# A change to a kernel

A Trainium2 kernel in Tile. Each change is traced through the code before it is run; then its result is given, and at the end why.

## The inputs

From the reference program:

~~~python
kernel_name = 'mk_adj_preln_d2_adj_256_6af9d3'
~~~

The reference program's inputs, by name, type and shape:

~~~text
x: float32 [128, 128, 256]
adj: float32 [128, 128, 128]
L0_gnn_weight: float32 [256, 256]
L0_gnn_bias: float32 [256]
L1_gnn_fc_w: float32 [256, 2048]
L1_gnn_fc_b: float32 [2048]
L1_gnn_q_w: float32 [256, 1]
L1_gnn_q_b: float32 [1]
L1_gnn_k_w: float32 [256, 1]
L1_gnn_k_b: float32 [1]
L1_gnn_fp_w: float32 [2048, 256]
L1_gnn_fp_b: float32 [256]
~~~

## The kernel

This version passes the check below.

~~~python
from contextlib import ExitStack
import concourse.bass as bass
import concourse.tile as tile
from concourse import mybir
from concourse.bass import ts
from concourse.masks import make_identity
from concourse._compat import with_exitstack
FP = mybir.dt.float32
AF = mybir.ActivationFunctionType
ALU = mybir.AluOpType
AX = mybir.AxisListType
PSUM = bass.MemoryType.PSUM
P = 128
D = 256
NC = D // P
H = 8
HD = H * D
GB = 4
Q = 32
NB = P // Q
NEG = -1000000000.0
EPS = 1e-5
@with_exitstack
def gnn_then_gat_kernel(
    ctx: ExitStack,
    tc: tile.TileContext,
    x: bass.AP,
    adj: bass.AP,
    w0: bass.AP,
    b0: bass.AP,
    fc_w: bass.AP,
    fc_b: bass.AP,
    q_w: bass.AP,
    q_b: bass.AP,
    k_w: bass.AP,
    k_b: bass.AP,
    fp_w: bass.AP,
    fp_b: bass.AP,
    out: bass.AP,
):
    nc = tc.nc
    NG = x.shape[0] // GB
    const = ctx.enter_context(tc.tile_pool(name="const", bufs=1))
    io = ctx.enter_context(tc.tile_pool(name="io", bufs=2))
    ident = const.tile([P, P], FP, name="ident")
    make_identity(nc, ident)
    eps = const.tile([P, 1], FP, name="eps")
    nc.vector.memset(eps, EPS)
    gp = ctx.enter_context(tc.tile_pool(name="group", bufs=2))
    at = ctx.enter_context(tc.tile_pool(name="attention", bufs=2))
    small = ctx.enter_context(tc.tile_pool(name="small", bufs=3))
    ps_m = ctx.enter_context(tc.tile_pool(name="ps_m", bufs=6, space=PSUM))
    ps_o = ctx.enter_context(tc.tile_pool(name="ps_o", bufs=1, space=PSUM))
    def load(g):
        xg = io.tile([P, GB, D], FP, name="xg", tag="xg")
        nc.sync.dma_start(xg, x[ts(g, GB)].rearrange("b n d -> n b d"))
        ag = io.tile([P, GB, P], FP, name="ag", tag="ag")
        nc.sync.dma_start(ag, adj[ts(g, GB)].rearrange("b n m -> n b m"))
        return xg, ag
    def load_blocks(s):
        s["agB"] = pool["un"].tile([P, GB, NB, Q], FP, name="agB", tag="agB", bufs=1)
        for j in range(NB):
            nc.sync.dma_start(
                s["agB"][ts(j, Q)],
                adj[ts(s["g"], GB), :, ts(j, Q)].rearrange("b (i r) c -> r b i c", r=Q),
            )
    first = load(0)
    w0_sb = const.tile([P, NC, D], FP, name="w0_sb")
    nc.sync.dma_start(w0_sb, w0.rearrange("(c p) o -> p c o", p=P))
    b0_bc = const.tile([P, D], FP, name="b0_bc")
    nc.sync.dma_start(b0_bc, b0.partition_broadcast(P))
    fpb_j = const.tile([P, D], FP, name="fpb_j")
    wts = const.tile([P, 7, H, P], FP, name="wts")
    wt = [wts[:, m] for m in range(7)]
    wqk = const.tile([P, NC, Q], FP, name="wqk")
    wqk_p = const.tile([P, NC, Q], FP, name="wqk_p")
    nc.gpsimd.memset(wqk_p, 0.0)
    mq = const.tile([P, 1], FP, name="mq")
    mk = const.tile([P, 1], FP, name="mk")
    lb = const.tile([P, 1], FP, name="lb")
    rb = const.tile([P, 1], FP, name="rb")
    heads = const.tile([P, H], FP, name="heads")
    setup = ExitStack()
    sp = setup.enter_context(tc.tile_pool(name="setup", bufs=1))
    turning = ExitStack()
    tp_ = turning.enter_context(tc.tile_pool(name="turning", bufs=1, side="right"))
    NK = HD // P
    ROWS = NK + 2 * NC
    rows_in = sp.tile([ROWS, P], FP, name="rows_in")
    nc.sync.dma_start(rows_in[0:NK], fc_b.rearrange("(k p) -> k p", p=P))
    nc.sync.dma_start(rows_in[NK : NK + NC], q_w.rearrange("(c p) o -> c (p o)", p=P))
    nc.sync.dma_start(rows_in[NK + NC : ROWS], k_w.rearrange("(c p) o -> c (p o)", p=P))
    fcw = tp_.tile([P, NC, HD], FP, name="fcw")
    for c in range(NC):
        nc.sync.dma_start(fcw[:, c], fc_w[ts(c, P)])
    fpw = sp.tile([P, NK, D], FP, name="fpw")
    qkb = sp.tile([P, 2], FP, name="qkb")
    def more_loads():
        nc.sync.dma_start(fpw, fp_w.rearrange("(k p) o -> p k o", p=P))
        nc.sync.dma_start(qkb[:, 0:1], q_b.partition_broadcast(P))
        nc.sync.dma_start(qkb[:, 1:2], k_b.partition_broadcast(P))
        for c in range(NC):
            nc.sync.dma_start(
                fpb_j.rearrange("p (j c q) -> p c j q", c=NC, q=Q)[:, c],
                fp_b.rearrange("(c j q) -> c j q", j=NB, q=Q)[c].partition_broadcast(P),
            )
    fcwT = sp.tile([P, NK, D], FP, name="fcwT")
    cols = sp.tile([P, ROWS], FP, name="cols")
    ones = sp.tile([P, P], FP, name="ones")
    nc.gpsimd.memset(ones, 1.0)
    fcb_qk = sp.tile([P, NC, NB, Q], FP, name="fcb_qk")
    nc.gpsimd.memset(fcb_qk, 0.0)
    def setup_rows():
        cp = ps_m.tile([P, ROWS], FP, name="cp", tag="m")
        nc.tensor.transpose(cp, rows_in, ident[0:ROWS, 0:ROWS])
        nc.vector.tensor_copy(cols, cp)
        for two in range(2):
            for c in range(NC):
                nc.gpsimd.tensor_tensor(
                    fcb_qk[:, c, :, two * H : two * H + H],
                    cols[:, 0:NK].rearrange("p (h c) -> p c h", c=NC)[:, c]
                    .unsqueeze(1)
                    .to_broadcast([P, NB, H]),
                    cols[:, NK + two * NC + c : NK + two * NC + c + 1]
                    .unsqueeze(2)
                    .to_broadcast([P, NB, H]),
                    ALU.mult,
                )
        rows = sp.tile([P, Q], FP, name="rows")
        nc.vector.tensor_reduce(
            rows, ident.rearrange("p (g r) -> p r g", r=Q), AX.X, ALU.add
        )
        nc.vector.tensor_reduce(mq, rows[:, 0:H], AX.X, ALU.add)
        nc.vector.tensor_reduce(mk, rows[:, H : 2 * H], AX.X, ALU.add)
        nc.vector.tensor_tensor(heads, rows[:, 0:H], rows[:, H : 2 * H], ALU.add)
    def setup_turn(c):
        for k4 in range(NK // 4):
            tp = ps_m.tile([P, 4, P], FP, name="tp", tag="m")
            for kk in range(4):
                nc.tensor.transpose(tp[:, kk, :], fcw[:, c, ts(4 * k4 + kk, P)], ident)
            copy = nc.vector.tensor_copy if k4 % 2 else nc.scalar.copy
            copy(
                fcwT[:, ts(k4, 4)].rearrange("p k (j c q) -> p k j c q", c=NC, q=Q)[:, :, :, c],
                tp.rearrange("p k (j q) -> p k j q", q=Q),
            )
    def setup_wqk(c):
        qk_cols = cols[:, NK:ROWS].rearrange("p (two c) -> p c two", two=2)
        wp = ps_m.tile([P, H, 2], FP, name="wp", tag="m")
        for h in range(H):
            for kk in range(NC):
                nc.tensor.matmul(
                    wp[:, h, :],
                    lhsT=fcwT[:, NC * h + kk, ts(c, P)],
                    rhs=qk_cols[:, kk, :],
                    start=(kk == 0),
                    stop=(kk == NC - 1),
                )
        nc.vector.tensor_copy(
            wqk_p[:, c, 0 : 2 * H].rearrange("p (two h) -> p two h", two=2),
            wp.rearrange("p h two -> p two h"),
        )
    def setup_wqk_order():
        for j in range(NB):
            for c in range(NC):
                n = 2 * (j % 2) + c
                nc.vector.tensor_copy(wqk[ts(j, Q), c], wqk_p[ts(n, Q), j // 2])
    def setup_weights(h, c, on_dve):
        to = (slice(0, 5, 4), slice(1, 3))
        mp = ps_m.tile([P, D], FP, name="mp", tag="m")
        for kk in range(NC):
            nc.tensor.matmul(
                mp,
                lhsT=fcwT[:, NC * h + kk, ts(c, P)],
                rhs=fpw[:, NC * h + kk, :],
                start=(kk == 0),
                stop=(kk == NC - 1),
            )
        copy = nc.vector.tensor_copy if on_dve else nc.scalar.copy
        copy(wts[:, to[c], h, :], mp.rearrange("p (o c) -> p o c", c=P))
    def setup_bias():
        bp = ps_m.tile([P, 1], FP, name="bp", tag="m")
        for kk in range(NC):
            nc.tensor.matmul(
                bp,
                lhsT=fcb_qk[:, kk].rearrange("p g r -> p (g r)"),
                rhs=ones[:, 0:1],
                start=(kk == 0),
                stop=(kk == NC - 1),
            )
        bias = sp.tile([P, 1], FP, name="bias")
        both = sp.tile([P, 1], FP, name="both")
        nc.vector.scalar_tensor_tensor(both, mq, qkb[:, 0:1], bp, ALU.mult, ALU.add)
        nc.vector.scalar_tensor_tensor(bias, mk, qkb[:, 1:2], both, ALU.mult, ALU.add)
        nc.vector.scalar_tensor_tensor(lb, bias, mq, mk, ALU.mult, ALU.add)
        nc.vector.scalar_tensor_tensor(rb, bias, mk, mq, ALU.mult, ALU.add)
    NV = NK - 4
    fb = sp.tile([P, D], FP, name="fb")
    fb2 = sp.tile([P, NK - NV, D], FP, name="fb2")
    def setup_fb(k):
        col = cols[:, k : k + 1]
        if k == 0:
            nc.vector.tensor_scalar(fb, fpw[:, k], col, None, ALU.mult)
        else:
            nc.vector.scalar_tensor_tensor(fb, fpw[:, k], col, fb, ALU.mult, ALU.add)
    def setup_fb2():
        n = NK - NV
        nc.gpsimd.tensor_tensor(
            fb2, fpw[:, NV:NK], cols[:, NV:NK].unsqueeze(2).to_broadcast([P, n, D]), ALU.mult
        )
        while n > 1:
            n //= 2
            nc.gpsimd.tensor_tensor(fb2[:, 0:n], fb2[:, 0:n], fb2[:, n : 2 * n], ALU.add)
    def setup_fpb():
        bp = ps_m.tile([P, D], FP, name="fb_ps", tag="m")
        nc.tensor.matmul(bp, lhsT=ones, rhs=fb, start=True, stop=False)
        nc.tensor.matmul(bp, lhsT=ones, rhs=fb2[:, 0], start=False, stop=True)
        nc.vector.tensor_tensor(
            fpb_j.rearrange("p (j c q) -> p c j q", c=NC, q=Q),
            bp.rearrange("p (c j q) -> p c j q", j=NB, q=Q),
            fpb_j.rearrange("p (j c q) -> p c j q", c=NC, q=Q),
            ALU.add,
        )
    def setup_sums(half):
        hs = ts(half, H // 2)
        nc.gpsimd.tensor_tensor(wt[6][:, hs], wt[2][:, hs], wt[4][:, hs], ALU.subtract)
        nc.vector.tensor_tensor(wt[4][:, hs], wt[4][:, hs], wt[0][:, hs], ALU.subtract)
        nc.vector.tensor_tensor(wt[5][:, hs], wt[2][:, hs], wt[4][:, hs], ALU.subtract)
        nc.gpsimd.tensor_tensor(wt[3][:, hs], wt[1][:, hs], wt[5][:, hs], ALU.subtract)
    def stats(s, key, src, b0):
        if b0 == 0:
            s[key] = small.tile([P, GB, 2], FP, name="mv", tag="mv")
        st = small.tile([P, 2, 6], FP, name="st", tag="st")
        for b in range(2):
            nc.vector.bn_stats(st[:, b, :], src[:, b0 + b, :])
            nc.vector.bn_aggr(s[key][:, b0 + b, :], st[:, b, :])
    def scale(s, key):
        rstd = small.tile([P, GB], FP, name="rstd", tag="rstd")
        nc.scalar.activation(rstd, s[key][:, :, 1], AF.Sqrt, bias=eps)
        nc.vector.reciprocal(rstd, rstd)
        nb = small.tile([P, GB], FP, name="nb", tag="nb")
        nc.vector.scalar_tensor_tensor(nb, s[key][:, :, 0], -1.0, rstd, ALU.mult, ALU.mult)
        s[key, "by"] = (rstd, nb)
    def apply(s, key, b, dst, src):
        rstd, nb = s[key, "by"]
        nc.scalar.activation(
            dst, src, AF.Relu, bias=nb[:, b : b + 1], scale=rstd[:, b : b + 1]
        )
    def begin(s):
        s["xg"], s["ag"] = load(s["g"]) if s["g"] else first
    def n1_stats(s, half):
        stats(s, "n1", s["xg"], 2 * half)
    def n1_scale(s):
        scale(s, "n1")
    def n1_apply(s, half):
        if half == 0:
            s["h"] = gp.tile([P, GB, D], FP, name="h", tag="h", bufs=1)
        for b in range(2 * half, 2 * half + 2):
            apply(s, "n1", b, s["h"][:, b], s["xg"][:, b])
    def add_b0(s):
        nc.gpsimd.tensor_tensor(
            s["xg"], s["xg"], b0_bc.unsqueeze(1).to_broadcast([P, GB, D]), ALU.add
        )
    def make_mask(s):
        s["mask"] = gp.tile([P, GB, P], FP, name="mask", tag="mask")
        nc.gpsimd.tensor_scalar(s["mask"], s["ag"], -1.0, -NEG, ALU.add, ALU.mult)
    def turn_blocks(s):
        s["adjT"] = gp.tile([P, GB, P], FP, name="adjT", tag="adjT", bufs=1)
        nc.vector.transpose(
            s["adjT"].rearrange("p b m -> p (b m)"), s["agB"].rearrange("p b i r -> p (b i r)")
        )
    def turn_adj(s):
        tp = ps_m.tile([P, GB, P], FP, name="adj_ps", tag="m")
        for b in range(GB):
            nc.tensor.transpose(tp[:, b, :], s["ag"][:, b, :], ident)
        s["adjT"] = gp.tile([P, GB, P], FP, name="adjT", tag="adjT", bufs=1)
        nc.scalar.copy(s["adjT"], tp)
    def first_a(s, b2):
        if b2 == 0:
            s["ahT"] = gp.tile([P, GB, NC, P], FP, name="ahT", tag="ahT", bufs=1)
        pp = ps_m.tile([P, 2, NC, P], FP, name="ah_ps", tag="m")
        for bb in range(2):
            b = 2 * b2 + bb
            for c in range(NC):
                nc.tensor.matmul(
                    pp[:, bb, c, :],
                    lhsT=s["h"][:, b, ts(c, P)],
                    rhs=s["adjT"][:, b, :],
                    start=True,
                    stop=True,
                )
        nc.scalar.copy(s["ahT"][:, ts(b2, 2)], pp)
    def first_b(s, b2):
        if b2 == 0:
            s["x1"] = gp.tile([P, GB, D], FP, name="x1", tag="x1", bufs=4)
        op = ps_m.tile([P, 2, D], FP, name="x1_ps", tag="m")
        for bb in range(2):
            for c in range(NC):
                nc.tensor.matmul(
                    op[:, bb, :],
                    lhsT=s["ahT"][:, 2 * b2 + bb, c, :],
                    rhs=w0_sb[:, c, :],
                    start=(c == 0),
                    stop=(c == NC - 1),
                )
        nc.vector.tensor_tensor(
            s["x1"][:, ts(b2, 2), :], op, s["xg"][:, ts(b2, 2), :], ALU.add
        )
    def n2_stats(s, half):
        stats(s, "n2", s["x1"], 2 * half)
    def n2_scale(s):
        scale(s, "n2")
    def n2_apply(s, half):
        if half == 0:
            s["h2"] = gp.tile([P, GB, NB, NC, Q], FP, name="h2", tag="h2", bufs=3)
        for b in range(2 * half, 2 * half + 2):
            apply(
                s, "n2", b, s["h2"][:, b],
                s["x1"][:, b].rearrange("p (c j q) -> p j c q", j=NB, q=Q),
            )
    def move_h2(s):
        s["hb"] = pool["un"].tile([P, NB, GB, NC, Q], FP, name="h2B", tag="h2B", bufs=1)
        for i in range(NB):
            for j in range(NB):
                nc.sync.dma_start(s["hb"][ts(j, Q), i], s["h2"][ts(i, Q), :, j])
    def turn_h2_blocks(s):
        s["h2T"] = gp.tile([P, GB, NC, P], FP, name="h2T", tag="h2T", bufs=1)
        nc.vector.transpose(
            s["h2T"].rearrange("p b c (i r) -> p i (b c) r", r=Q),
            s["hb"].rearrange("p i b c q -> p i (b c) q"),
        )
    def turn_h2(s, b2):
        if b2 == 0:
            s["h2T"] = gp.tile([P, GB, NC, P], FP, name="h2T", tag="h2T", bufs=1)
        tp = ps_m.tile([P, 2, NC, P], FP, name="h2T_ps", tag="m")
        for bb in range(2):
            for c in range(NC):
                nc.tensor.transpose(
                    tp[:, bb, c, :],
                    s["h2"][:, 2 * b2 + bb].rearrange("p j c q -> p (j c q)")[:, ts(c, P)],
                    ident,
                )
        nc.scalar.copy(s["h2T"][:, ts(b2, 2)], tp)
    def make_qk(s, w=wqk):
        qk = ps_m.tile([P, P], FP, name="qk_ps", tag="m")
        for b in range(GB):
            for c in range(NC):
                nc.tensor.matmul(
                    qk[ts(b, Q), :],
                    lhsT=w[:, c, :],
                    rhs=s["h2T"][:, b, c, :],
                    start=(c == 0),
                    stop=(c == NC - 1),
                )
        s["left"] = gp.tile([P, P], FP, name="left", tag="left")
        nc.vector.tensor_scalar(s["left"], qk, mq, lb, ALU.mult, ALU.add)
        kr = small.tile([P, P], FP, name="kr", tag="kr")
        nc.vector.tensor_scalar(kr, qk, mk, rb, ALU.mult, ALU.add)
        s["right"] = gp.tile([P, NB, H, Q], FP, name="right", tag="right", bufs=1)
        nc.gpsimd.tensor_tensor(
            s["right"],
            heads.unsqueeze(1).unsqueeze(3).to_broadcast([P, NB, H, Q]),
            kr.rearrange("p (j c) -> p j c", c=Q).unsqueeze(2).to_broadcast([P, NB, H, Q]),
            ALU.mult,
        )
    def logits(s, half, bs=range(GB)):
        js = ts(half, NB // 2)
        for b in bs:
            lp = ps_m.tile([P, NB // 2, H, Q], FP, name="logits", tag="m")
            s["l", half, b] = lp
            nc.tensor.matmul(
                lp,
                lhsT=s["left"][ts(b, Q), :],
                rhs=s["right"][ts(b, Q), js],
                start=True,
                stop=True,
            )
    def masked(s, half, bs=range(GB)):
        js = ts(half, NB // 2)
        for b in bs:
            if half == 0 and b % 2 == 0:
                s["a", b // 2] = at.tile([P, NB, 2, H, Q], FP, name="attn", tag="attn", bufs=3)
            nc.vector.tensor_tensor(
                s["a", b // 2][:, js, b % 2],
                s["l", half, b],
                s["mask"][:, b, :]
                .rearrange("p (j c) -> p j c", c=Q)[:, js]
                .unsqueeze(2)
                .to_broadcast([P, NB // 2, H, Q]),
                ALU.add,
            )
    def head_max(s, b):
        a = s["a", b // 2][:, :, b % 2]
        nc.vector.scalar_tensor_tensor(a, a, 0.01, a, ALU.mult, ALU.max)
        nmax = s["nmax", b] = small.tile([P, H], FP, name="nmax", tag="nmax", bufs=4)
        nc.vector.tensor_reduce(
            nmax, a.rearrange("p j h c -> p h j c"), AX.XY, ALU.max, negate=True
        )
        s["total", b] = small.tile([P, H], FP, name="total", tag="total", bufs=4)
    def exps(s, b, h0, nh):
        a = s["a", b // 2][:, :, b % 2]
        for h in range(h0, h0 + nh):
            nc.scalar.activation(
                a[:, :, h, :], a[:, :, h, :], AF.Exp,
                bias=s["nmax", b][:, h : h + 1], accum_out=s["total", b][:, h : h + 1],
            )
    def normal(s, b):
        a = s["a", b // 2][:, :, b % 2]
        total = s["total", b]
        nc.vector.reciprocal(total, total)
        nc.gpsimd.tensor_tensor(
            a, a, total.unsqueeze(1).unsqueeze(3).to_broadcast([P, NB, H, Q]), ALU.mult
        )
    def move(s, pair, queues=(nc.sync,)):
        ab = at.tile([P, NB, 2, H, Q], FP, name="attnB", tag="attnB")
        for i in range(NB):
            for j in range(NB):
                queues[(i + j) % len(queues)].dma_start(
                    ab[ts(j, Q), i], s["a", pair][ts(i, Q), j]
                )
        s["ab", pair] = ab
    def turn(s, b):
        aT = s["aT", b] = pool["attnT"].tile([P, H, P], FP, name="attnT", tag="attnT")
        nc.vector.transpose(
            aT.rearrange("p h (i r) -> p i h r", r=Q), s["ab", b // 2][:, :, b % 2]
        )
    HU = H // 2
    def aggregate(u, b, c):
        s, pair, half = u["s"], u["pair"], u["half"]
        u["g", b, c] = ps_m.tile([P, HU, P], FP, name="g_ps", tag="m")
        nc.tensor.matmul(
            u["g", b, c],
            lhsT=s["h2"][:, 2 * pair + b].rearrange("p j c q -> p (j c q)")[:, ts(c, P)],
            rhs=s["aT", 2 * pair + b][:, ts(half, HU), :],
            start=True,
            stop=True,
        )
    def take(u, b, c):
        g, f = u["g", b, c], u["f"]
        def new(m):
            f[m] = pool["un"].tile([P, HU, P], FP, name=f"f{m}", tag=f"f{m}")
            return f[m]
        if (b, c) == (0, 0):
            nc.scalar.copy(new(0), g)
        elif (b, c) == (1, 1):
            nc.scalar.copy(new(3), g)
        elif (b, c) == (1, 0):
            nc.vector.tensor_tensor(new(4), g, f[3], ALU.add)
            nc.vector.tensor_tensor(new(6), f[0], g, ALU.subtract)
            nc.gpsimd.tensor_tensor(new(5), f[4], f[0], ALU.subtract)
        else:
            nc.scalar.copy(new(1), g)
            nc.gpsimd.tensor_tensor(new(2), f[1], f[5], ALU.subtract)
    SLOT = [(0, 0), (0, 3), (1, 2), (0, 1), (0, 2), (1, 0), (1, 1)]
    ORDER = [("g", 0, 0), 3, 0, ("g", 1, 1), 1, 4, ("g", 1, 0), 6, 5, ("g", 0, 1), 2]
    FIRST = (3, 6)
    LAST = (4, 2)
    def multiply(u, m):
        half = u["half"]
        bank, slot = SLOT[m]
        if half == 0 and m in FIRST:
            u["s"]["acc", u["pair"], bank] = ps_o.tile(
                [P, 4, P], FP, name=f"acc{bank}", tag=f"acc{bank}"
            )
        acc = u["s"]["acc", u["pair"], bank]
        for h in range(HU):
            nc.tensor.matmul(
                acc[:, slot, :],
                lhsT=u["f"][m][:, h, :],
                rhs=wt[m][:, half * HU + h, :],
                start=(half == 0 and h == 0 and m in FIRST),
                stop=(half == 1 and h == HU - 1 and m in LAST),
            )
    def combine(u, m):
        s, pair = u["s"], u["pair"]
        z = s["z"][:, ts(pair, 2), :].rearrange("p b (h o) -> p (b h) o", o=P)
        def add(o, a, b):
            nc.vector.tensor_tensor(o, a, b, ALU.add)
        def both(t):
            return t.unsqueeze(1).to_broadcast([P, 2, P])
        acc = s["acc", pair, m == 2]
        if m == 4:
            p1 = small.tile([P, P], FP, name="p1", tag="p1", bufs=2)
            w = s["w"] = small.tile([P, 2, P], FP, name="w", tag="w", bufs=2)
            nc.vector.tensor_copy(p1, acc[:, 0])
            add(w, acc[:, 1:3], both(p1))
            add(z[:, 0], acc[:, 3], p1)
        elif m == 2:
            w = s["w"]
            p6 = small.tile([P, P], FP, name="p6", tag="p6", bufs=2)
            v = small.tile([P, 2, P], FP, name="v", tag="v", bufs=2)
            nc.vector.tensor_copy(p6, acc[:, 0])
            add(v, acc[:, 1:3], both(p6))
            add(z[:, 2:4], w, both(v[:, 0]))
            add(z[:, 1], w[:, 1], v[:, 1])
    def residual_a(s, pair):
        h = s["h2"][:, ts(pair, 2)].rearrange("p b j c q -> p b (j c q)")
        nc.gpsimd.tensor_tensor(h, h, fpb_j.unsqueeze(1).to_broadcast([P, 2, D]), ALU.add)
    def residual_b(s, pair):
        for b in range(2 * pair, 2 * pair + 2):
            z = s["z"][:, b].rearrange("p (c j q) -> p j c q", j=NB, q=Q)
            nc.gpsimd.tensor_tensor(z, z, s["h2"][:, b], ALU.add)
    def sigmoid(s, b0, nb):
        z = s["z"][:, b0 : b0 + nb]
        nc.scalar.activation(z, z, AF.Sigmoid)
    def finish(s, b0, nb):
        bs = slice(b0, b0 + nb)
        nc.gpsimd.tensor_tensor(s["z"][:, bs], s["z"][:, bs], s["x1"][:, bs], ALU.add)
        nc.sync.dma_start(
            out[GB * s["g"] + b0 : GB * s["g"] + b0 + nb].rearrange("b n d -> n b d"),
            s["z"][:, bs],
        )
    PLAN = [
        (0, "u", take, 0, 0, 0),
        (1, 1, logits, 0),
        (1, 1, masked, 0),
        (1, 2, add_b0),
        (3, "u", take, 0, 1, 1),
        (4, 1, logits, 1),
        (4, 1, masked, 1),
        (4, 2, make_mask),
        (6, 1, head_max, 0),
        (8, "u", take, 0, 1, 0),
        (9, "u", take, 0, 0, 1),
        (9, "u", combine, -1, 4),
        (9, 1, exps, 0, 0, 4),
        (10, 1, head_max, 1),
        (11, "u", take, 1, 0, 0),
        (11, "u", combine, -1, 2),
        (11, -1, residual_b, 1),
        (11, 1, exps, 0, 4, 4),
        (12, 1, normal, 0),
        (13, 2, first_a, 0),
        (13, 2, first_a, 1),
        (13, 1, exps, 1, 0, 1),
        (13, 1, head_max, 2),
        (14, "u", take, 1, 1, 1),
        (14, 1, exps, 1, 1, 3),
        (15, 1, exps, 1, 4, 4),
        (12, 0, turn, 2),
        (16, 0, turn, 3),
        (16, 2, first_b, 0),
        (17, 1, normal, 1),
        (17, "u", take, 1, 1, 0),
        (17, 1, exps, 2, 0, 4),
        (18, 2, first_b, 1),
        (18, 1, exps, 2, 4, 2),
        (18, 1, head_max, 3),
        (19, 2, n2_stats, 0),
        (20, "u", take, 1, 0, 1),
        (20, 1, exps, 2, 6, 2),
        (20, 1, move, 0),
        (21, 0, residual_a, 0),
        (21, 2, n2_stats, 1),
        (21, 1, exps, 3, 0, 2),
        (22, 1, normal, 2),
        (22, "u", take, 2, 0, 0),
        (23, 1, exps, 3, 2, 3),
        (24, 1, exps, 3, 5, 3),
        (25, "u", take, 2, 1, 1),
        (25, -1, sigmoid, 0, GB),
        (26, 2, n2_scale),
        (26, 3, n1_scale),
        (26, 1, normal, 3),
        (27, "u", combine, 1, 4),
        (27, 2, n2_apply, 0),
        (28, 2, n2_apply, 1),
        (28, 2, move_h2),
        (28, "u", take, 2, 1, 0),
        (29, 3, n1_apply, 0),
        (29, 1, turn, 0),
        (30, 4, begin),
        (30, 3, load_blocks),
        (38, 3, turn_blocks),
        (30, 1, move, 1),
        (31, "u", take, 2, 0, 1),
        (31, 1, turn, 1),
        (32, "u", combine, 1, 2),
        (32, 0, residual_b, 0),
        (33, "u", take, 3, 0, 0),
        (34, 3, n1_apply, 1),
        (34, -1, finish, 0, GB),
        (36, "u", take, 3, 1, 1),
        (40, 2, turn_h2_blocks),
        (41, 2, make_qk),
        (39, "u", take, 3, 1, 0),
        (39, 4, n1_stats, 0),
        (41, 4, n1_stats, 1),
        (42, "u", take, 3, 0, 1),
        (43, 0, residual_a, 1),
    ]
    groups = [{"g": g} for g in range(NG)]
    pool = {}
    ctx.enter_context(
        tc.manual_schedule(
            engines={
                mybir.EngineType.PE,
                mybir.EngineType.Activation,
                mybir.EngineType.DVE,
                mybir.EngineType.Pool,
                mybir.EngineType.SP,
            }
        )
    )
    s0, s1, s2, s3 = groups[:4]
    begin(s0)
    begin(s1)
    more_loads()
    for half in range(2):
        n1_stats(s0, half)
    n1_scale(s0)
    turn_adj(s0)
    for half in range(2):
        n1_apply(s0, half)
    setup_rows()
    first_a(s0, 0)
    first_a(s0, 1)
    add_b0(s0)
    make_mask(s0)
    first_b(s0, 0)
    first_b(s0, 1)
    setup_turn(0)
    for half in range(2):
        n2_stats(s0, half)
    n2_scale(s0)
    setup_turn(1)
    turning.close()
    pool["attnT"] = ctx.enter_context(tc.tile_pool(name="attnT", bufs=4, side="right"))
    n2_apply(s0, 0)
    n2_apply(s0, 1)
    for half in range(2):
        n1_stats(s1, half)
    n1_scale(s1)
    setup_bias()
    begin(s2)
    setup_fb2()
    for k in range(NV):
        setup_fb(k)
    setup_wqk(0)
    turn_h2(s0, 0)
    turn_h2(s0, 1)
    setup_wqk(1)
    make_qk(s0, wqk_p)
    for half in range(2):
        n1_apply(s1, half)
    turn_adj(s1)
    make_mask(s1)
    add_b0(s1)
    for half in range(2):
        n1_stats(s2, half)
    logits(s0, 0, (0, 1))
    logits(s0, 1, (0, 1))
    masked(s0, 0, (0, 1))
    masked(s0, 1, (0, 1))
    first_a(s1, 0)
    first_a(s1, 1)
    head_max(s0, 0)
    exps(s0, 0, 0, H)
    head_max(s0, 1)
    first_b(s1, 0)
    first_b(s1, 1)
    exps(s0, 1, 0, H)
    setup_weights(0, 0, True)
    normal(s0, 0)
    n2_stats(s1, 0)
    setup_weights(0, 1, True)
    n2_stats(s1, 1)
    setup_weights(1, 0, True)
    normal(s0, 1)
    setup_weights(1, 1, True)
    n2_scale(s1)
    n1_scale(s2)
    for half in range(2):
        n2_apply(s1, half)
    for h in range(2, 4):
        setup_weights(h, 0, True)
        setup_weights(h, 1, True)
    turn_h2(s1, 0)
    turn_h2(s1, 1)
    move(s0, 0, (nc.sync, nc.sync, nc.scalar))
    setup_weights(4, 0, True)
    setup_weights(4, 1, True)
    make_qk(s1, wqk_p)
    setup_wqk_order()
    logits(s0, 0, (2, 3))
    masked(s0, 0, (2, 3))
    logits(s0, 1, (2, 3))
    masked(s0, 1, (2, 3))
    for h in range(5, H):
        setup_weights(h, 0, False)
        setup_weights(h, 1, False)
    head_max(s0, 2)
    setup_sums(0)
    setup_fpb()
    exps(s0, 2, 0, H)
    turn(s0, 0)
    turn(s0, 1)
    setup.close()
    pool["un"] = ctx.enter_context(tc.tile_pool(name="unit", bufs=2))
    FIRST_PLAN = [
        (0, load_blocks, s2),
        (1, normal, s0, 2),
        (8, turn_blocks, s2),
        (1, head_max, s0, 3),
        (1, n1_apply, s2, 0),
        (1, n1_apply, s2, 1),
        (3, exps, s0, 3, 0, H),
        (5, begin, s3),
        (6, normal, s0, 3),
        (6, move, s0, 1),
        (7, setup_sums, 1),
        (18, turn, s0, 2),
        (18, turn, s0, 3),
        (21, n1_stats, s3, 0),
        (22, n1_stats, s3, 1),
    ]
    units = [None]
    for g in range(NG):
        cur = groups[g]
        cur["z"] = gp.tile([P, GB, D], FP, name="z", tag="z")
        last = units[-1]
        units = [{"s": cur, "pair": i // 2, "half": i % 2, "f": {}} for i in range(4)]
        for slot in range(4 * len(ORDER)):
            n, i = divmod(slot, len(ORDER))
            o = ORDER[i]
            if isinstance(o, tuple):
                aggregate(units[n], o[1], o[2])
            elif n or last:
                multiply(units[n - 1] if n else last, o)
            if g == 0:
                for at_, f, *args in FIRST_PLAN:
                    if at_ == slot:
                        f(*args)
            for at_, who, f, *args in PLAN:
                if at_ != slot or (g == 0 and f is turn and who == 0):
                    continue
                if who == "u":
                    u = last if args[0] < 0 else units[args[0]]
                    if u:
                        f(u, *args[1:])
                elif g + who in range(NG):
                    f(groups[g + who], *args)
            if g == NG - 1 and slot == 33:
                sigmoid(cur, 0, 2)
            if g == NG - 1 and slot == 35:
                finish(cur, 0, 2)
    for o in ORDER:
        if not isinstance(o, tuple):
            multiply(units[3], o)
            combine(units[3], o)
    residual_b(cur, 1)
    sigmoid(cur, 2, 2)
    finish(cur, 2, 2)
_INS = [
    "x", "adj", "L0_gnn_weight", "L0_gnn_bias", "L1_gnn_fc_w", "L1_gnn_fc_b", "L1_gnn_q_w",
    "L1_gnn_q_b", "L1_gnn_k_w", "L1_gnn_k_b", "L1_gnn_fp_w", "L1_gnn_fp_b",
]
_OUTS = [((128, 128, 256), "float32")]
def kernel(**inputs):
    import numpy as _np
    import concourse.bacc as _bacc
    import concourse.tile as _tile
    from concourse import mybir as _mybir
    from concourse.bass_utils import run_bass_kernel_spmd as _run
    nc = _bacc.Bacc("TRN2", target_bir_lowering=False, num_devices=1)
    arrays, args = {}, []
    for name in _INS:
        a = _np.ascontiguousarray(inputs[name])
        arrays[f"in_{name}_dram"] = a
        args.append(nc.dram_tensor(f"in_{name}_dram", a.shape, _mybir.dt.from_np(a.dtype), kind="ExternalInput").ap())
    for i, (shape, dtype) in enumerate(_OUTS):
        dt = _mybir.dt.from_np(_np.dtype(dtype))
        args.append(nc.dram_tensor(f"out_{i}_dram", shape, dt, kind="ExternalOutput").ap())
    with _tile.TileContext(nc) as tc:
        gnn_then_gat_kernel(tc, *args)
    r = _run(nc, [arrays], core_ids=[0])
    got = tuple(r.results[0][f"out_{i}_dram"] for i in range(len(_OUTS)))
    return got[0]
~~~

## The check

Each version is built for the chip and then run in the instruction-level simulator with its race detector on. The run must end, and the outputs must be finite and agree with the reference within bounds. A version can fail by a data race, a semaphore race, a deadlock, NaN or inf, wrong values, a read of memory that it has not written, or a refusal by the build. The simulator fills memory that was never written with NaN and refuses most reads of bytes that still belong to an earlier tile. Tile gives a tile its slot at its first write; tiles of one tag take their slots in the order in which the code first writes them, while other ready work may be reordered; a deadlock over slots is found when the kernel is built.

## Change 1, to the kernel above

~~~diff
--- before.py
+++ after.py
@@ -44,8 +44,8 @@
     io = ctx.enter_context(tc.tile_pool(name="io", bufs=2))
     ident = const.tile([P, P], FP, name="ident")
     make_identity(nc, ident)
-    eps = const.tile([P, 1], FP, name="eps")
-    nc.vector.memset(eps, EPS)
+    power = const.tile([P, 2, GB], FP, name="power")
+    nc.vector.memset(power, -0.5)
     gp = ctx.enter_context(tc.tile_pool(name="group", bufs=2))
     at = ctx.enter_context(tc.tile_pool(name="attention", bufs=2))
     small = ctx.enter_context(tc.tile_pool(name="small", bufs=3))
@@ -233,13 +233,18 @@
         for b in range(2):
             nc.vector.bn_stats(st[:, b, :], src[:, b0 + b, :])
             nc.vector.bn_aggr(s[key][:, b0 + b, :], st[:, b, :])
-    def scale(s, key):
-        rstd = small.tile([P, GB], FP, name="rstd", tag="rstd")
-        nc.scalar.activation(rstd, s[key][:, :, 1], AF.Sqrt, bias=eps)
-        nc.vector.reciprocal(rstd, rstd)
-        nb = small.tile([P, GB], FP, name="nb", tag="nb")
-        nc.vector.scalar_tensor_tensor(nb, s[key][:, :, 0], -1.0, rstd, ALU.mult, ALU.mult)
-        s[key, "by"] = (rstd, nb)
+    def scale(*norms):
+        n = len(norms)
+        rstd = small.tile([P, n, GB], FP, name="rstd", tag="rstd")
+        for i, (s, key) in enumerate(norms):
+            nc.vector.tensor_scalar(rstd[:, i], s[key][:, :, 1], EPS, None, ALU.add)
+        nc.gpsimd.tensor_tensor(rstd, rstd, power[:, 0:n], ALU.pow)
+        for i, (s, key) in enumerate(norms):
+            nb = small.tile([P, GB], FP, name="nb", tag="nb")
+            nc.vector.scalar_tensor_tensor(
+                nb, s[key][:, :, 0], -1.0, rstd[:, i], ALU.mult, ALU.mult
+            )
+            s[key, "by"] = (rstd[:, i], nb)
     def apply(s, key, b, dst, src):
         rstd, nb = s[key, "by"]
         nc.scalar.activation(
@@ -249,8 +254,6 @@
         s["xg"], s["ag"] = load(s["g"]) if s["g"] else first
     def n1_stats(s, half):
         stats(s, "n1", s["xg"], 2 * half)
-    def n1_scale(s):
-        scale(s, "n1")
     def n1_apply(s, half):
         if half == 0:
             s["h"] = gp.tile([P, GB, D], FP, name="h", tag="h", bufs=1)
@@ -307,8 +310,11 @@
         )
     def n2_stats(s, half):
         stats(s, "n2", s["x1"], 2 * half)
-    def n2_scale(s):
-        scale(s, "n2")
+    def scale_both(s):
+        norms = [(s, "n2")]
+        if s["g"] + 1 < NG:
+            norms.append((groups[s["g"] + 1], "n1"))
+        scale(*norms)
     def n2_apply(s, half):
         if half == 0:
             s["h2"] = gp.tile([P, GB, NB, NC, Q], FP, name="h2", tag="h2", bufs=3)
@@ -317,11 +323,15 @@
                 s, "n2", b, s["h2"][:, b],
                 s["x1"][:, b].rearrange("p (c j q) -> p j c q", j=NB, q=Q),
             )
-    def move_h2(s):
-        s["hb"] = pool["un"].tile([P, NB, GB, NC, Q], FP, name="h2B", tag="h2B", bufs=1)
+    def move_h2(s, part):
+        if part == 0:
+            s["hb"] = pool["un"].tile([P, NB, GB, NC, Q], FP, name="h2B", tag="h2B", bufs=1)
         for i in range(NB):
             for j in range(NB):
-                nc.sync.dma_start(s["hb"][ts(j, Q), i], s["h2"][ts(i, Q), :, j])
+                if part == (i % 2 and j > 1):
+                    (nc.scalar if i % 2 else nc.sync).dma_start(
+                        s["hb"][ts(j, Q), i], s["h2"][ts(i, Q), :, j]
+                    )
     def turn_h2_blocks(s):
         s["h2T"] = gp.tile([P, GB, NC, P], FP, name="h2T", tag="h2T", bufs=1)
         nc.vector.transpose(
@@ -511,12 +521,12 @@
         )
     PLAN = [
         (0, "u", take, 0, 0, 0),
-        (1, 1, logits, 0),
-        (1, 1, masked, 0),
+        (0, 1, logits, 0),
+        (0, 1, masked, 0),
         (1, 2, add_b0),
         (3, "u", take, 0, 1, 1),
-        (4, 1, logits, 1),
-        (4, 1, masked, 1),
+        (3, 1, logits, 1),
+        (3, 1, masked, 1),
         (4, 2, make_mask),
         (6, 1, head_max, 0),
         (8, "u", take, 0, 1, 0),
@@ -528,6 +538,7 @@
         (11, "u", combine, -1, 2),
         (11, -1, residual_b, 1),
         (11, 1, exps, 0, 4, 4),
+        (12, 0, turn, 2),
         (12, 1, normal, 0),
         (13, 2, first_a, 0),
         (13, 2, first_a, 1),
@@ -536,12 +547,12 @@
         (14, "u", take, 1, 1, 1),
         (14, 1, exps, 1, 1, 3),
         (15, 1, exps, 1, 4, 4),
-        (12, 0, turn, 2),
         (16, 0, turn, 3),
         (16, 2, first_b, 0),
         (17, 1, normal, 1),
         (17, "u", take, 1, 1, 0),
         (17, 1, exps, 2, 0, 4),
+        (18, 3, load_blocks),
         (18, 2, first_b, 1),
         (18, 1, exps, 2, 4, 2),
         (18, 1, head_max, 3),
@@ -551,37 +562,36 @@
         (20, 1, move, 0),
         (21, 0, residual_a, 0),
         (21, 2, n2_stats, 1),
+        (21, 2, scale_both),
         (21, 1, exps, 3, 0, 2),
         (22, 1, normal, 2),
         (22, "u", take, 2, 0, 0),
         (23, 1, exps, 3, 2, 3),
         (24, 1, exps, 3, 5, 3),
         (25, "u", take, 2, 1, 1),
-        (25, -1, sigmoid, 0, GB),
-        (26, 2, n2_scale),
-        (26, 3, n1_scale),
         (26, 1, normal, 3),
         (27, "u", combine, 1, 4),
         (27, 2, n2_apply, 0),
-        (28, 2, n2_apply, 1),
-        (28, 2, move_h2),
+        (27, 2, n2_apply, 1),
+        (28, 4, begin),
+        (28, 2, move_h2, 0),
         (28, "u", take, 2, 1, 0),
-        (29, 3, n1_apply, 0),
         (29, 1, turn, 0),
-        (30, 4, begin),
-        (30, 3, load_blocks),
-        (38, 3, turn_blocks),
         (30, 1, move, 1),
         (31, "u", take, 2, 0, 1),
+        (31, 2, move_h2, 1),
         (31, 1, turn, 1),
         (32, "u", combine, 1, 2),
         (32, 0, residual_b, 0),
         (33, "u", take, 3, 0, 0),
-        (34, 3, n1_apply, 1),
-        (34, -1, finish, 0, GB),
+        (33, -1, sigmoid, 0, GB),
+        (35, -1, finish, 0, GB),
         (36, "u", take, 3, 1, 1),
-        (40, 2, turn_h2_blocks),
-        (41, 2, make_qk),
+        (36, 2, turn_h2_blocks),
+        (37, 3, n1_apply, 0),
+        (38, 3, turn_blocks),
+        (38, 2, make_qk),
+        (39, 3, n1_apply, 1),
         (39, "u", take, 3, 1, 0),
         (39, 4, n1_stats, 0),
         (41, 4, n1_stats, 1),
@@ -607,7 +617,7 @@
     more_loads()
     for half in range(2):
         n1_stats(s0, half)
-    n1_scale(s0)
+    scale((s0, "n1"))
     turn_adj(s0)
     for half in range(2):
         n1_apply(s0, half)
@@ -621,7 +631,7 @@
     setup_turn(0)
     for half in range(2):
         n2_stats(s0, half)
-    n2_scale(s0)
+    scale((s0, "n2"))
     setup_turn(1)
     turning.close()
     pool["attnT"] = ctx.enter_context(tc.tile_pool(name="attnT", bufs=4, side="right"))
@@ -629,7 +639,7 @@
     n2_apply(s0, 1)
     for half in range(2):
         n1_stats(s1, half)
-    n1_scale(s1)
+    scale((s1, "n1"))
     setup_bias()
     begin(s2)
     setup_fb2()
@@ -667,8 +677,7 @@
     setup_weights(1, 0, True)
     normal(s0, 1)
     setup_weights(1, 1, True)
-    n2_scale(s1)
-    n1_scale(s2)
+    scale((s1, "n2"), (s2, "n1"))
     for half in range(2):
         n2_apply(s1, half)
     for h in range(2, 4):
@@ -710,8 +719,8 @@
         (7, setup_sums, 1),
         (18, turn, s0, 2),
         (18, turn, s0, 3),
-        (21, n1_stats, s3, 0),
-        (22, n1_stats, s3, 1),
+        (19, n1_stats, s3, 0),
+        (20, n1_stats, s3, 1),
     ]
     units = [None]
     for g in range(NG):
~~~

### Trace

1. The diff in order:
 - `eps` gives way to `power` [128,2,4], filled with -0.5.
 - `scale` takes several norms. One `rstd` [128,n,4] is filled by DVE adds and raised by a Pool `ALU.pow`, with one `nb` per norm.
 - `n1_scale` and `n2_scale` go, and `scale_both` comes.
 - `move_h2` splits into parts over two DMA queues.
 - PLAN moves: logits/masked to 0 and 3, `load_blocks` to 18, scaling to 21, the second `n2_apply` to 27, `begin` to 28, `sigmoid` to 33, `finish` to 35, `turn_h2_blocks` to 36, `make_qk` to 38, `n1_apply` to 37 and 39. `turn` 2 moves only in list position.
 - The setup calls are renamed. FIRST_PLAN takes `n1_stats` of s3 at 19 and 20.

2. Names: does anything still read `eps`, `n1_scale` or `n2_scale`? The only reader of `eps` was the Sqrt activation, which is deleted. The setup calls are `scale((s0, "n1"))`, `scale((s0, "n2"))`, `scale((s1, "n1"))` and `scale((s1, "n2"), (s2, "n1"))`. `groups` is bound before any `scale_both` call. Nothing dangles.

3. Operands of `scale`. With n=1, `rstd` is [128,1,4] and `power[:, 0:n]` is [128,1,4]; with n=2 both are [128,2,4]. `rstd[:, i]` is [128,4], so `rstd[:, b : b + 1]` in `apply` is [128,1]. All three Pool operands are fp32 in SBUF, so the PSUM ban does not apply. Is `ALU.pow` accepted on Pool? The Trainium skill does not say, and no printed line refuses it; this remains a residual doubt. The value is (var+1e-5)^-0.5 with var at least about 0, so it is finite and equals the former reciprocal square root.

4. Who writes `power` and `rstd`? The DVE memset writes all 8 words of `power`. Each `rstd[:, i]` is written by a `tensor_scalar` before the pow covers exactly 0:n. The pow crosses DVE to Pool, then back to DVE for `nb` and to ACT for `apply`. All are tile accesses, which Tile orders with semaphores. Size: `rstd` grows from 16 to 32 bytes and `power` is 32 against 4, at most tens of bytes per partition.

5. Are the statistics ready for `scale_both`? At g=0, slot 21, s=s2 and the partner is s3. FIRST_PLAN runs before PLAN in a slot, with s3 loaded at 5 and its stats at 19 and 20. `n2_stats` of s2 are at 19 and 21, listed before `scale_both`. At g=1 the norms are s3 n2 and s4 n1; s4 n1 came from who=4 at slots 39 and 41 of g=0. At g=29 (NG=32), s is group 31, and `s["g"] + 1 < NG` is false, so only n2 is scaled. At g=30 the who=2 entry is skipped. The order holds at both ends.

6. Slots of `nb` (bufs=3), now two per call. In setup: s0 n1, s0 n2, s1 n1, then s1 n2 and s2 n1 reuse the first two, whose applies precede. At g=0 slot 21 the sixth reuses s1 n1, and the seventh reuses s1 n2; both were applied in setup. In steady state the previous pair is finished by slots 27/28-equivalent 27 and by 39 of the preceding trip. `rstd` and `mv`, also three deep, release still earlier. No later reader waits behind a reused slot.

7. `move_h2`: does `part == (i % 2 and j > 1)` cover 16 blocks once each? For i=0,2 the value is 0: eight DMAs in part 0 on SP. For i=1,3 with j=0,1 it is False, equal to 0: four in part 0 on ACT. For j=2,3 it is True, equal to 1: four in part 1 on ACT. That makes 8+4+4=16. The tile is created in part 0 at slot 28, part 1 runs at 31, and the DVE read is at 36. The Trainium skill says DMAs on separate queues are not ordered among themselves. Their destinations are disjoint, and Tile makes the DVE transpose wait for each. `h2` is written at 27, before both parts, and next altered by `residual_a` two trips later.

8. Adjacency and inputs. `load_blocks` of s3 at 18 writes the single `agB`; s2's reader `turn_blocks` ran at 8. At g=1, s4's load at 18 follows s3's transpose at 38 of g=0. `begin` of s4 at 28 reuses s2's `xg`, last read by `first_b` at 18, and s2's `ag`, last read by `make_mask` at 4. The single `h` is rewritten at 37 after `first_a` at 13; the single `adjT` at 38 likewise. `add_b0` on s3's `xg` falls at g=1 slot 1, after `n1_apply` at 37 and 39. These close on order in the code.

9. PSUM tag `m`, six banks. Slot 0 puts one `g_ps`, taken at once, then four logits read by `masked`: five. Slot 3 repeats this. The (1,0) bank from slot 6 lives to 8, with no logits between. Slot 13 adds two, and `make_qk` at 38 one. Every bank's former reader precedes its reuse in code order, so in-order engines cannot form a cycle here.

10. Attention tiles. At g=0 slot 0, `masked` creates s1's pairs as the third and fourth `attn`; the fourth reuses s0 pair 0, moved in setup. At g=1 the fifth reuses s0 pair 1, moved at slot 6 of g=0, and the sixth reuses s1 pair 0, moved at 20. `right` (one slot) is rewritten at 38, after logits at 0 and 3. `mask` for s2 at slot 4 takes s0's slot. In setup, `right` of s1 on Pool waits for s0's later logits; those need PE and DVE only, and the new pow for s1 stands earlier on Pool, so no loop arises.

11. Outputs. `sigmoid` for the previous group at 33 follows its `combine` at 9 and 11 and `residual_b` at 11; `finish` is at 35. `z` has two slots: group g+1 first writes at slot 27 of its trip, after `finish` of g-1 at 35 of trip g. `x1` has four: g+3 is written at slot 16 of trip g+1, after that `finish`. In the last trip, `sigmoid(cur, 0, 2)` at 33 follows `combine` and `residual_b` at 32.

12. No fault is found. The riskiest new access is the pow feeding both norms at slot 21. It is closed by s3's stats at 19 and 20 and by `scale_both` standing after `n2_stats`. The remaining doubt is acceptance of `ALU.pow` on Pool. The forecast is a pass.

Verdict before the run: it passes the check (chance of passing: 86 in 100).

### Result

The version passed the check.

## Why change 1 passed

A near version read memory that it had not written, or went out of bounds:

~~~text
RuntimeError: Attempt to read data for sbuf tensor mv_919 (id: 135) accessed memory that's potentially conflicting with
  - mv_480 (line 231, id: 76)
~~~

From that version to this one:

~~~diff
--- before.py
+++ after.py
@@ -720,6 +720,6 @@
         (18, turn, s0, 2),
         (18, turn, s0, 3),
-        (21, n1_stats, s3, 0),
-        (22, n1_stats, s3, 1),
+        (19, n1_stats, s3, 0),
+        (20, n1_stats, s3, 1),
     ]
     units = [None]
~~~

The tightest place is `scale_both` at g=0, slot 21. It scales group s2 for "n2" and its partner s3 for "n1", and `s[key][:, :, 1]` reads all four graphs of each `mv`. `stats` writes only two graphs per call and makes the tile when `b0 == 0`, so both halves must stand earlier in code order.

In the passing version `(19, n1_stats, s3, 0)` and `(20, n1_stats, s3, 1)` do. The s2 halves stand at 19 and 21, the latter listed before `scale_both`.

In the near version the s3 halves are at 21 and 22. FIRST_PLAN runs before PLAN within a slot, so half 0 has made the tile when `scale_both` reads it, but half 1 comes a slot later. Graphs 2 and 3 still hold an earlier tile's bytes. The message says so: a read of `mv_919` conflicts with `mv_480`. Likely these are s3's "n1" tile and s1's "n2" tile, which share one of the three slots. No later write can order an earlier read.

In the kernel before the change, `(26, 3, n1_scale)` came after 21 and 22; moving scaling to 21 removed that margin. The rule comes from the code's order, confirmed by the message.

The trace in hindsight. Step 5 decided it: it placed s3's stats at 19 and 20 ahead of `scale_both` at 21 and had FIRST_PLAN run before PLAN, and step 12 named this as the riskiest access.

Step 6 is false in "`rstd` and `mv`, also three deep, release still earlier": `apply` reads `rstd` as `scale` in the same activation that reads `nb` as `bias`, so `rstd` is not released earlier. It has room because each call of `scale` makes one `rstd` tile, shared by that call's one or two norms.

The result settles step 3's doubt: the build and simulator accept `ALU.pow` in this fp32 `tensor_tensor` on Pool. Its behaviour on a chip was not run.

To carry over. When a change merges two scalings into one earlier call, check for every source, in the first trip's separate plan too, that all partial writes of the statistics tile stand before the call that reads the whole tile.
